# A change to a kernel

A Trainium2 kernel in raw Bass. Each change is traced through the code before it is run; then its result is given, and at the end why.

## The kernel

This version passes the check below. Parts that the changes do not touch are left out, as marked.

~~~python
from contextlib import ExitStack
import concourse.bass as bass
from concourse import mybir
def conditional_residual_mlps(
    nc: bass.Bass,
    x: bass.AP,
    language: bass.AP,
    kind: bass.AP,
    W1: bass.AP,
    b1: bass.AP,
    W2: bass.AP,
    b2: bass.AP,
# ... lines 13 to 22 left out
):
    f32 = mybir.dt.float32
    f32r = mybir.dt.float32r
    i32 = mybir.dt.int32
    ALU = mybir.AluOpType
    ACT = mybir.ActivationFunctionType
    AX = mybir.AxisListType
    B, S, D = x.shape
    L, _, A = W1.shape
    E, _, F = expert_wi.shape
    SH = share_wi.shape[0]
    T = gate_vecs.shape[0]
    G = SH + 1
    P = 128
    HB = P // A
    NH = B // HB
    HT = HB * S
    FC = F // P
    M = SH + E
# ... lines 42 to 62 stand in the diff
            return ctx.enter_context(nc.sbuf_tensor(name, shape, dt))
        def sem(name):
            return ctx.enter_context(nc.semaphore(name))
        x_in = sb("x_in", [P, B, D])
        lang_p = sb("lang_p", [P, B], i32)
        kind_p = sb("kind_p", [P, B], i32)
# ... lines 69 to 75 left out
        w_raw = sb("w_raw", [P, 2, M, F])
# ... lines 77 to 85 left out
        hbd = sb("hbd", [P, NH, HT])
        xT_beta = sb("xT_beta", [P, B * S])
        z = sb("z", [P, B, D])
        stats = sb("stats", [P, B, 6])
        mv = sb("mv", [P, B, 2])
        minus_half = sb("minus_half", [P, PAIR])
# ... lines 92 to 99 stand in the diff
        hl = sb("hl", [P, NBUF, HT], f32r)
        mix = sb("mix", [P, G, B * S])
        gq = sb("gq", [P, T, E])
# ... lines 103 to 110 stand in the diff
        gsum = sb("gsum", [P, NH, HB])
        grec = sb("grec", [P, NH, HB])
        g = sb("g", [P, NH, HB, G])
        prod = sb("prod", [P, G, S])
        prod2 = sb("prod2", [P, G // 2, S])
        prod1 = sb("prod1", [P, PAIR, S])
        comb = sb("comb", [P, B, S])
        last = sb("last", [P, HB, S])
        o_sb = sb("o_sb", [P, B, D])
        bank = [ctx.enter_context(nc.psum_tensor(f"bank{n}", [P, 512], f32)) for n in range(8)]
        h_ps = bank[0:NBUF]
        b1_ps = bank[1]
        cols_ps = bank[0]
        acc = bank[3:5]
        xt_ps = [bank[5], bank[3]]
        w1_ps = bank[6]
        y_ps = [bank[7], bank[5]]
        zt_ps = [bank[1:3], [bank[6], bank[5]]]
# ... lines 129 to 142 stand in the diff
        s_langno = sem("s_langno")
        s_zero = sem("s_zero")
# ... lines 145 to 158 left out
        s_z = sem("s_z")
        s_zt = sem("s_zt")
# ... lines 161 to 168 stand in the diff
        s_mm2 = sem("s_mm2")
        s_out = sem("s_out")
# ... lines 171 to 177 stand in the diff
        s_gd = sem("s_gd")
        s_ge = sem("s_ge")
        s_g = sem("s_g")
        s_comb = sem("s_comb")
        s_ot = sem("s_ot")
        s_o = sem("s_o")
        s_store = sem("s_store")
        s_last = sem("s_last")
        s_part = sem("s_part")
        s_dve = sem("s_dve")
        s_pool = sem("s_pool")
        def half(h):
            return slice(h * HB, (h + 1) * HB)
        def cols(h):
            return slice(h * HT, (h + 1) * HT)
        def seq(b):
            return slice(b * S, (b + 1) * S)
        def pair(n):
# ... lines 196 to 214 stand in the diff
            for j in js:
                lang = engine.value_load(lang_p[0:1, h * HB + j:h * HB + j + 1], min_val=0, max_val=L - 1)
                engine.dma_start(W1s[:, h * HB + j, :],
                                 W1[bass.ds(lang, 1), :, :].rearrange("l d a -> (l d) a")).then_inc(s_w1[h], 16)
                langs.append(lang)
            for j, lang in zip(js, langs):
                engine.dma_start(W2s[A * j:A * j + A, h, :],
                                 W2[bass.ds(lang, 1), :, :].rearrange("l a d -> (l a) d")).then_inc(s_w2[h], 16)
        @block.sync
# ... lines 224 to 249 stand in the diff
        def _(pool):
            chain = [0]
            def link(ins):
                chain[0] += 1
                ins.then_inc(s_pool, 1)
# ... lines 255 to 260 stand in the diff
            pool.dma_start(par_l[:, 1, :], gamma).then_inc(s_gb, 16)
# ... lines 262 to 305 stand in the diff
            link(nc.gpsimd.tensor_tensor(prod[:, :, :].rearrange("p (i b) s -> p i b s", i=2),
                                         mix[:, 0:2, pair(n)].rearrange("p i (b s) -> p i b s", s=S),
                                         g[:, 1, j, 0:2].rearrange("p b i -> p i b").unsqueeze(3)
                                         .to_broadcast([P, 2, PAIR, S]), ALU.mult))
            link(nc.gpsimd.tensor_tensor(prod2[:, :, :], prod[:, 0:2, :], prod[:, 2:4, :], ALU.add))
            link(nc.gpsimd.tensor_tensor(prod1[:, :, :], prod2[:, :, :],
                                         x1T[:, pair(n)].rearrange("p (b s) -> p b s", s=S), ALU.add))
            pool.wait_ge(s_out, reads_until(LAST - 1))
            link(nc.gpsimd.tensor_tensor(prod[:, 0:2, :], mix[:, 2, pair(n)].rearrange("p (b s) -> p b s", s=S),
                                         g[:, 1, j, 2:3].to_broadcast([P, PAIR, S]), ALU.mult))
            nc.gpsimd.tensor_tensor(comb[:, b, :], prod1[:, :, :], prod[:, 0:2, :], ALU.add).then_inc(s_part, 1)
        @block.scalar
        def _(act):
            act.wait_ge(s_one, 1)
            nc.scalar.activation(one[:, 1:2], one[:, 0:1], ACT.Exp)
            act.dma_start(b1_l[:, :, :], b1.rearrange("l (r a) -> l r a", r=1).to_broadcast([L, HB, A])).then_inc(s_b1in, 16)
# ... lines 322 to 324 left out
            act.dma_start(x_in[:, half(1), :], x[half(1), :, :].rearrange("b s d -> s b d")).then_inc(s_x[1], 16)
# ... lines 326 to 331 left out
            def adapter_relu(h, js):
# ... lines 333 to 335 left out
                for j in js:
                    rows = slice(A * j, A * j + A)
                    nc.scalar.activation(hbd[rows, h, seq(j)], w1_ps[rows, seq(j)], ACT.Relu,
# ... lines 339 to 357 stand in the diff
                if r == GATE_RUN:
                    dst, src = dst[:, :, 0], src[:, :, 0]
                nc.scalar.activation(dst, src, ACT.Copy).then_inc(s_out, 1)
            def gate_exp(h):
                act.wait_ge(s_gd, h + 1)
                nc.scalar.activation(ge[:, h, :, :], ge[:, h, :, :], ACT.Exp).then_inc(s_ge, 1)
            def last_term(b):
# ... lines 365 to 371 stand in the diff
            adapter_relu(0, (0, 1))
            add_beta(0)
            act.wait_ge(s_gvq, 1)
            nc.scalar.activation(gq[:, :, :], gq[:, :, :], ACT.Exp).then_inc(s_gve, 1)
            act.wait_ge(s_xt, 2)
            nc.scalar.activation(xT[:, cols(1)], xt_ps[1][:, :], ACT.Copy).then_inc(s_xtc, 1)
# ... lines 378 to 380 left out
            weights_high(0, 1)
            weights_high(1, 0)
            for u, (r, c) in enumerate(UNITS):
                hidden_high(u)
                if u == 0:
# ... lines 386 to 402 stand in the diff
                last_term(b)
            result(2)
        @block.vector
        def _(dve):
            chain = [0]
            def link(ins):
                chain[0] += 1
                ins.then_inc(s_dve, 1)
                dve.wait_ge(s_dve, chain[0])
# ... lines 412 to 414 left out
            nc.vector.memset(ones[:, :], 1.0).then_inc(s_ones, 1)
            dve.wait_ge(s_lang, 16)
# ... lines 417 to 422 stand in the diff
                for j in js:
                    rows = slice(A * j, A * j + A)
                    nc.vector.tensor_scalar(hbd[rows, h, seq(j)], w1_ps[rows, seq(j)],
                                            cols_c[rows, 0, h * HB + j:h * HB + j + 1], 0.0, ALU.add,
                                            ALU.max).then_inc(s_h0a[h], 1)
            def norm_stats(n):
                h = n // 2
                dve.wait_ge(s_y, h + 1)
                for b in range(n * PAIR, (n + 1) * PAIR):
                    nc.vector.bn_stats(stats[:, b, :], y_ps[h][:, seq(b - h * HB)]).then_inc(s_stat, 1)
                for b in range(n * PAIR, (n + 1) * PAIR):
                    dve.wait_ge(s_stat, b + 1)
                    nc.vector.bn_aggr(mv[:, b, :], stats[:, b, :]).then_inc(s_mv, 1)
            def norm_apply(n):
                h = n // 2
                dve.wait_ge(s_rstd, n + 1)
                for b in range(n * PAIR, (n + 1) * PAIR):
                    dve.wait_ge(s_mv, b + 1)
                    nc.vector.tensor_scalar(z[:, b, :], y_ps[h][:, seq(b - h * HB)], mv[:, b, 0:1], rstd[:, b:b + 1],
                                            ALU.subtract, ALU.mult).then_inc(s_z, 1)
            def x1_transposed(n):
                h, k = divmod(n, 2)
                dve.wait_ge(s_zt, n + 1)
                dve.wait_ge(s_xb, PAIR * (n + 1))
                for i in range(PAIR):
                    b = n * PAIR + i
                    ins = nc.vector.scalar_tensor_tensor(out=x1T[:, seq(b)], in0=zt_ps[h][k][:, seq(i)],
                                                         scalar=cols_c[:, 1, b:b + 1], in1=xT_beta[:, seq(b)],
                                                         op0=ALU.mult, op1=ALU.add)
# ... lines 452 to 483 stand in the diff
                                               in0=gh_ps[:, 0:HB].unsqueeze(2).to_broadcast([P, HB, G]), scalar=0.0,
                                               in1=gw2[:, :].unsqueeze(1).to_broadcast([P, HB, G]), op0=ALU.max,
                                               op1=ALU.mult).then_inc(s_gp, 1)
            def gate_shift(h):
# ... lines 488 to 490 left out
                nc.vector.tensor_tensor(ge[:, h, :, :], logits, gmax[:, h, :].unsqueeze(2).to_broadcast([P, HB, G]),
                                        ALU.subtract).then_inc(s_gd, 1)
            def gate_weights(h):
# ... lines 494 to 496 left out
                nc.vector.tensor_tensor(g[:, h, :, :], ge[:, h, :, :], grec[:, h, :].unsqueeze(2).to_broadcast([P, HB, G]),
                                        ALU.mult).then_inc(s_g, 1)
                dve.wait_ge(s_g, h + 1)
            done = {}
            def mixture_term(i, b):
                if b in done:
# ... lines 503 to 509 stand in the diff
                    ins.then_inc(s_comb, 1)
                else:
                    chain[0] += 1
                    ins.then_inc(s_dve, 1)
                    done[b] = chain[0]
            dve.wait_ge(s_cols, 1)
# ... lines 516 to 524 stand in the diff
            dve.wait_ge(s_gv, 16)
            link(nc.vector.tensor_scalar(gv[:, :, :], gv[:, :, :], 10.0, None, ALU.mult))
            link(nc.vector.tensor_reduce(gm[:, :], gv[:, :, :], AX.X, ALU.max))
            nc.vector.tensor_tensor(gq[:, :, :], gv[:, :, :], gm[:, :].unsqueeze(2).to_broadcast([P, T, E]),
                                    ALU.subtract).then_inc(s_gvq, 1)
# ... lines 530 to 534 left out
            x1_transposed(0)
            x1_transposed(1)
            x1_low(0)
            x1_low(1)
            weights_low(0, 1)
# ... lines 540 to 576 stand in the diff
            dve.wait_ge(s_o, PAIRS - 1)
            nc.vector.tensor_copy(o_sb[:, B - PAIR:B, :].rearrange("p b d -> p (b d)"),
                                  t_ps[PAIRS - 1][:, 0:PAIR * S]).then_inc(s_o, 1)
        @block.tensor
        def _(pe):
# ... lines 582 to 609 left out
            def transpose_z(n):
                h, k = divmod(n, 2)
                pe.wait_ge(s_z, PAIR * (n + 1))
                if n == 2:
                    pe.wait_ge(s_h0a[1], HB)
                for i in range(PAIR):
                    mm = nc.tensor.transpose(zt_ps[h][k][:, seq(i)], z[:, n * PAIR + i, :], ident[:, :])
# ... lines 617 to 655 stand in the diff
                                          start=(i == 0), stop=(i == G - 1))
                mm.then_inc(s_ga, 1)
            def gate_logits(h):
                pe.wait_ge(s_gp, h + 1)
# ... lines 660 to 668 stand in the diff
                        mm = nc.tensor.matmul(dst, last[:, b - HB, :], ident[:, :], start=False, stop=True)
                    else:
                        mm = nc.tensor.transpose(dst, comb[:, b, :], ident[:, :])
                mm.then_inc(s_ot, 1)
# ... lines 673 to 703 left out
            for u, (r, c) in enumerate(UNITS):
                if u + AHEAD < len(UNITS):
                    first_product(u + AHEAD)
                for h in range(NH):
# ... lines 708 to 725 stand in the diff
        'L0_cond_beta', 'L1_cond_expert_wi', 'L1_cond_expert_wo', 'L1_cond_share_wi', 'L1_cond_share_wo',
        'L1_cond_gate_vecs', 'L1_cond_gate_w1', 'L1_cond_gate_w2']
def kernel(**inputs):
# ... lines 729 to 738 left out
    shape = inputs['x'].shape
    args.append(nc.dram_tensor("out_0_dram", shape, _mybir.dt.from_np(_np.dtype('float32')),
                               kind="ExternalOutput").ap())
# ... lines 742 to 744 left out
~~~

## The check

Each version is built for the chip and then run in the instruction-level simulator with its race detector on. The run must end, and the outputs must be finite and agree with the reference within bounds. A version can fail by a data race, a semaphore race, a deadlock, NaN or inf, wrong values, a read of memory that it has not written, or a refusal by the build. The simulator fills memory that was never written with NaN and refuses most reads of bytes that still belong to an earlier tile.

## Change 1, to the kernel above

~~~diff
--- before.py
+++ after.py
@@ -42,21 +42,30 @@
     EPS = 1e-5
     assert S == P and D == P and HT == 512 and E == T + 1 and NH == 2 and FC == 4
     ALL, PARTS = None, (0, 1)
-    RUNS = ([(0, m, ALL) for m in range(M)] + [(1, m, ALL) for m in range(SH, M)]
-            + [(1, m, part) for part in PARTS for m in range(SH)])
+    EXTRA, BASE, PR = 2, B, B // 2
+    SLOTS = EXTRA + BASE
+    RUNS = ([("shared", 0, m, ALL) for m in range(SH)]
+            + [("extra", x) for x in range(EXTRA)] + [("base", k) for k in range(BASE)]
+            + [("shared", 1, m, part) for part in PARTS for m in range(SH)])
+    SETS, RING = SH + SLOTS, M - SH
     UNITS = [(r, c) for r in range(len(RUNS)) for c in range(FC)]
+    FIRST_SLOT, END_SLOT = SH, SH + SLOTS
     LAST = len(RUNS) - 1
     GATE_RUN = LAST - SH
-    HALF_RUNS = M
     WARM, WARM_A = 8, 2
     NBUF = 3
     AHEAD = NBUF - 1
     PAIR = 2
     PAIRS = B // PAIR
-    GATES = [HALF_RUNS * FC + 3, (GATE_RUN + 1) * FC + 1]
+    GATES = [END_SLOT * FC + 5, (GATE_RUN + 1) * FC + 1]
+    BY_POOL = (0, 1)
     LAST_BY_ACT = (HB, HB + 1)
-    MIXTURE_AT = [(4, 0, HB), (5, 0, HB + 1), (6, 1, HB), (7, 1, HB + 1), (9, 2, HB), (10, 2, HB + 1)]
-    RESULTS = [10, 14]
+    MIXTURE_AT = [[(4 + i, i % G, b) for b in (2, 3) for i in range(G * (b - 2), G * (b - 1))],
+                  [(4, 0, HB), (5, 0, HB + 1), (6, 1, HB), (7, 1, HB + 1), (9, 2, HB), (10, 2, HB + 1)]]
+    HIGH_AT = {1: [(2, 0)], 2: [(2, 1)], 4: [(3, 0)], 5: [(3, 1)], 6: [(4, 0)], 7: [(4, 1)], 10: [(5, 0)], 11: [(5, 1)]}
+    for w in range(SH + 3, SETS):
+        HIGH_AT.update({(w - 3) * FC + 1: [(w, 0)], (w - 3) * FC + 3: [(w, 1)]})
+    RESULTS = {16: 1, 18: 0}
     ctx = ExitStack()
     with ctx:
         def sb(name, shape, dt=f32):
@@ -92,8 +101,9 @@
         ve = sb("ve", [P, B])
         rstd = sb("rstd", [P, B])
         x1T = sb("x1T", [P, B * S])
-        x1h = sb("x1h", [P, B * S], f32r)
-        x1l = sb("x1l", [P, B * S], f32r)
+        x1hl = sb("x1hl", [P, B, 2, S], f32r)
+        xs = sb("xs", [P, B, 2, S], f32r)
+        xe = sb("xe", [P, EXTRA, 2, S], f32r)
         wh = sb("wh", [P, 2, M, F], f32r)
         wl = sb("wl", [P, 2, M, F], f32r)
         hh = sb("hh", [P, NBUF, HT], f32r)
@@ -103,8 +113,27 @@
         gm = sb("gm", [P, T])
         gs = sb("gs", [P, T])
         kind_f = sb("kind_f", [P, B])
-        wt = sb("wt", [P, 2, T, B])
-        wexp = sb("wexp", [P, E, B])
+        seq_no = sb("seq_no", [P, B])
+        key = sb("key", [P, B])
+        sq = sb("sq", [P, B, B])
+        sq2 = sb("sq2", [P, B, B])
+        rank = sb("rank", [P, B])
+        ts = sb("ts", [P, PR, 2])
+        pd = sb("pd", [P, PR])
+        tri = sb("tri", [P, PR, PR])
+        before = sb("before", [P, PR])
+        xr = sb("xr", [P, EXTRA, PR])
+        xm = sb("xm", [P, EXTRA, PR])
+        xu = sb("xu", [P, EXTRA, PR])
+        xw = sb("xw", [P, EXTRA, PR])
+        N_TAB = 2 * B + 2 * EXTRA
+        tab = sb("tab", [P, N_TAB])
+        tab_i = sb("tab_i", [P, N_TAB], i32)
+        code = sb("code", [P, 2 * B + EXTRA * PR])
+        picked = sb("picked", [P, 2 * T, 2 * B + EXTRA * PR])
+        wslot = sb("wslot", [P, 2 * B + EXTRA * PR])
+        es = sb("es", [P, B, S])
+        ex = sb("ex", [P, EXTRA, S])
         gprod = sb("gprod", [P, NH, HB, G])
         gmax = sb("gmax", [P, NH, HB])
         ge = sb("ge", [P, NH, HB, G])
@@ -129,14 +158,14 @@
         gh_ps = bank[6]
         gl_ps = gh_ps[:, P:]
         last_acc = bank[7]
-        t_ps = [bank[5], bank[7], bank[0], bank[1]]
+        t_ps = [bank[5], bank[5], bank[0], bank[1]]
         s_lang, s_kind, s_b1in, s_par, s_gv, s_gate = (
             sem(n) for n in ("s_lang", "s_kind", "s_b1in", "s_par", "s_gv", "s_gate"))
         s_x = [sem(f"s_x_half{h}") for h in range(NH)]
         s_w1 = [sem(f"s_w1_half{h}") for h in range(NH)]
         s_w2 = [sem(f"s_w2_half{h}") for h in range(NH)]
-        s_wi = [sem(f"s_wi{m}") for m in range(M)]
-        s_wo = [sem(f"s_wo{m}") for m in range(M)]
+        s_wi = [sem(f"s_wi{w}") for w in range(SETS)]
+        s_wo = [sem(f"s_wo{w}") for w in range(SETS)]
         s_ident = sem("s_ident")
         s_gb = sem("s_gb")
         s_ones = sem("s_ones")
@@ -161,8 +190,8 @@
         s_x1 = sem("s_x1")
         s_x1h = sem("s_x1h")
         s_x1l = sem("s_x1l")
-        s_wh = [sem(f"s_wh{m}") for m in range(M)]
-        s_wl = [sem(f"s_wl{m}") for m in range(M)]
+        s_wh = [sem(f"s_wh{w}") for w in range(SETS)]
+        s_wl = [sem(f"s_wl{w}") for w in range(SETS)]
         s_mm1 = sem("s_mm1")
         s_hh = sem("s_hh")
         s_hl = sem("s_hl")
@@ -171,7 +200,13 @@
         s_gvq = sem("s_gvq")
         s_gve = sem("s_gve")
         s_gvp = sem("s_gvp")
-        s_wexp = sem("s_wexp")
+        s_seqno = sem("s_seqno")
+        s_tab = sem("s_tab")
+        s_wslot = sem("s_wslot")
+        s_xs = sem("s_xs")
+        s_xe = sem("s_xe")
+        s_es = sem("s_es")
+        s_ret = sem("s_ret")
         s_ga = sem("s_ga")
         s_gp = sem("s_gp")
         s_gl = sem("s_gl")
@@ -196,19 +231,40 @@
             return slice(n * PAIR * S, (n + 1) * PAIR * S)
         def on_all(row):
             return row.rearrange("(a b) -> a b", a=1).to_broadcast([P, B])
-        READS = [1 if m < SH else HB for _, m, _ in RUNS]
+        READS = [2 if run[0] == "base" else 1 for run in RUNS]
         def reads_until(r):
             return sum(READS[:r + 1])
+        def set_of(r):
+            return RUNS[r][2] if RUNS[r][0] == "shared" else r - FIRST_SLOT + SH
+        def buf(w):
+            return w if w < SH else SH + (w - SH) % RING
+        def freed(w):
+            return (FIRST_SLOT + w - SH - RING + 1) * FC
         def tokens(row, part):
             if part is ALL:
                 return row
             n = S // len(PARTS)
             return row.rearrange("p (s t) -> p s t", t=S)[:, :, part * n:(part + 1) * n]
-        def packed(row, part):
-            return row if part is ALL else row[:, 0:HT // len(PARTS)].rearrange("p (s t) -> p s t", s=HB)
+        def packed(row, r):
+            run = RUNS[r]
+            if run[0] == "shared":
+                return row if run[3] is ALL else row[:, 0:HT // len(PARTS)].rearrange("p (s t) -> p s t", s=HB)
+            return row[:, 0:S] if run[0] == "extra" else row[:, 0:2 * S].rearrange("p (s t) -> p s t", s=2)
+        def x_of(r, lo):
+            run = RUNS[r]
+            if run[0] == "extra":
+                return xe[:, run[1], lo, :]
+            if run[0] == "base":
+                return xs[:, run[1] // 2 * 2:run[1] // 2 * 2 + 2, lo, :]
+            _, h, m, part = run
+            n = S // len(PARTS)
+            return x1hl[:, half(h), lo, slice(0, S) if part is ALL else slice(part * n, (part + 1) * n)]
         def acc_of(r):
-            h, m, part = RUNS[r]
+            if RUNS[r][0] != "shared":
+                return packed(acc[r % 2][:, :], r)
+            _, h, m, part = RUNS[r]
             return tokens((last_acc if part is not ALL and m == SH - 1 else acc[r % 2])[:, :], part)
+        results = list(RESULTS.values()) + list(range(len(RESULTS), PAIRS))
         block = ctx.enter_context(nc.Block())
         def load_adapters(engine, h, js):
             langs = []
@@ -224,26 +280,55 @@
         def _(sp):
             sp.dma_start(lang_p[:, :], on_all(language)).then_inc(s_lang, 16)
             sp.dma_start(x_in[:, half(0), :], x[half(0), :, :].rearrange("b s d -> s b d")).then_inc(s_x[0], 16)
-            def load_wi(m):
-                src = share_wi[m, :, :] if m < SH else expert_wi[m - SH, :, :]
-                sp.dma_start(w_raw[:, 0, m, :], src).then_inc(s_wi[m], 16)
-            def load_wo(m):
-                src = share_wo[m, :, :] if m < SH else expert_wo[m - SH, :, :]
-                sp.dma_start(w_raw[:, 1, m, :].rearrange("p (c d) -> p c d", d=D),
-                             src.rearrange("(c p) d -> p c d", p=P)).then_inc(s_wo[m], 16)
-            load_wi(0)
+            sp.dma_start(kind_p[:, :], on_all(kind)).then_inc(s_kind, 16)
+            def load_wi(w, src):
+                if w >= SH + RING:
+                    sp.wait_ge(s_wl[w - RING], 2)
+                sp.dma_start(w_raw[:, 0, buf(w), :], src).then_inc(s_wi[w], 16)
+            def load_wo(w, src):
+                sp.dma_start(w_raw[:, 1, buf(w), :].rearrange("p (c d) -> p c d", d=D),
+                             src.rearrange("(c p) d -> p c d", p=P)).then_inc(s_wo[w], 16)
+            def table(n, top):
+                return sp.value_load(tab_i[0:1, n:n + 1], min_val=0, max_val=top)
+            def load_slot(k):
+                e = table(2 * B + k if k < EXTRA else B + k - EXTRA, E - 1)
+                load_wi(SH + k, expert_wi[bass.ds(e, 1), :, :].rearrange("e d f -> (e d) f"))
+                load_wo(SH + k, expert_wo[bass.ds(e, 1), :, :].rearrange("e f d -> (e f) d"))
+            def put_back(p, order):
+                sp.wait_ge(s_es, p + 1)
+                for i in range(2):
+                    sp.dma_start(mix[:, 0, :].rearrange("p (b s) -> p b s", s=S)[:, bass.ds(order[2 * p + i], 1), :],
+                                 es[:, 2 * p + i:2 * p + i + 1, :]).then_inc(s_ret, 16)
+            load_wi(0, share_wi[0, :, :])
             sp.wait_ge(s_lang, 16)
             load_adapters(sp, 0, (0, 1))
             load_adapters(sp, 1, range(HB))
-            load_wo(0)
-            for m in range(1, M):
-                load_wi(m)
-                load_wo(m)
+            load_wo(0, share_wo[0, :, :])
+            for m in range(1, SH):
+                load_wi(m, share_wi[m, :, :])
+                load_wo(m, share_wo[m, :, :])
+            sp.wait_ge(s_tab, 1)
+            for k in range(RING):
+                load_slot(k)
             sp.dma_start(gw1[:, :, :], gate_w1.rearrange("(i p) d -> p i d", p=P)).then_inc(s_gate, 16)
             sp.dma_start(gw2[:, :], gate_w2).then_inc(s_gate, 16)
-            for n in range(PAIRS):
+            extras = [table(2 * B + EXTRA + k, B - 1) for k in range(EXTRA)]
+            order = [table(n, B - 1) for n in range(B)]
+            sp.wait_ge(s_x1h, PAIRS)
+            sp.wait_ge(s_x1l, PAIRS)
+            for k, b in enumerate(extras):
+                sp.dma_start(xe[:, k:k + 1, :, :].bitcast(f32), x1hl[:, :, :, :].bitcast(f32)[:, bass.ds(b, 1), :, :]).then_inc(s_xe, 16)
+            for n, b in enumerate(order):
+                sp.dma_start(xs[:, n:n + 1, :, :].bitcast(f32), x1hl[:, :, :, :].bitcast(f32)[:, bass.ds(b, 1), :, :]).then_inc(s_xs, 16)
+            for k in range(RING, SLOTS):
+                load_slot(k)
+                if k - RING < PR - 1:
+                    put_back(k - RING, order) if k - RING < PR - 2 else None
+            for p in range(PR - 2, PR):
+                put_back(p, order)
+            for i, n in enumerate(list(RESULTS.values()) + list(range(len(RESULTS), PAIRS))):
                 b = slice(n * PAIR, (n + 1) * PAIR)
-                sp.wait_ge(s_o, n + 1)
+                sp.wait_ge(s_o, i + 1)
                 sp.dma_start(out[b, :, :].rearrange("b s d -> s b d"), o_sb[:, b, :]).then_inc(s_store, 16)
             sp.wait_ge(s_store, 16 * PAIRS)
         @block.gpsimd
@@ -255,6 +340,8 @@
                 pool.wait_ge(s_pool, chain[0])
             nc.gpsimd.iota(lang_no[:, :], pattern=[[0, 1]], base=0, channel_multiplier=1,
                            allow_small_or_imprecise_dtypes=True).then_inc(s_langno, 1)
+            nc.gpsimd.iota(seq_no[:, :], pattern=[[1, B]], base=0, channel_multiplier=0,
+                           allow_small_or_imprecise_dtypes=True).then_inc(s_seqno, 1)
             link(nc.gpsimd.memset(ident[:, :], 0.0))
             nc.gpsimd.affine_select(out=ident[:, :], in_=ident[:, :], compare_op=ALU.not_equal, fill=1.0,
                                     base=0, pattern=[[-1, P]], channel_multiplier=1).then_inc(s_ident, 1)
@@ -262,44 +349,32 @@
             pool.dma_start(par_l[:, 2, :], beta).then_inc(s_gb, 16)
             pool.dma_start(gv[:, :, :].rearrange("p t e -> p (t e)"),
                            gate_vecs.rearrange("(o t) e -> o (t e)", o=1).to_broadcast([P, T * E])).then_inc(s_gv, 16)
-            pool.dma_start(kind_p[:, :], on_all(kind)).then_inc(s_kind, 16)
             link(nc.gpsimd.memset(minus_half[:, :], -0.5))
             def inverse_deviation(n):
                 pool.wait_ge(s_mv, PAIR * (n + 1))
                 b = slice(n * PAIR, (n + 1) * PAIR)
                 link(nc.gpsimd.tensor_scalar(ve[:, b], mv[:, b, 1], EPS, None, ALU.add))
                 nc.gpsimd.tensor_tensor(rstd[:, b], ve[:, b], minus_half[:, :], ALU.pow).then_inc(s_rstd, 1)
-            def weights_low(m, ks=(0, 1)):
+            def weights_low(w, ks=(0, 1)):
                 for k in ks:
-                    pool.wait_ge(s_wh[m], k + 1)
-                    nc.gpsimd.tensor_tensor(wl[:, k, m, :], w_raw[:, k, m, :], wh[:, k, m, :].bitcast(f32),
-                                            ALU.subtract).then_inc(s_wl[m], 1)
+                    pool.wait_ge(s_wh[w], k + 1)
+                    nc.gpsimd.tensor_tensor(wl[:, k, buf(w), :], w_raw[:, k, buf(w), :],
+                                            wh[:, k, buf(w), :].bitcast(f32), ALU.subtract).then_inc(s_wl[w], 1)
             inverse_deviation(0)
             inverse_deviation(1)
             weights_low(1, (1,))
-            weights_low(2)
-            weights_low(3)
-            pool.wait_ge(s_kind, 16)
-            link(nc.gpsimd.tensor_copy(kind_f[:, :], kind_p[:, :]))
-            pool.wait_ge(s_gvp, 1)
-            for k in range(2):
-                for t in range(T):
-                    dst = wexp[:, E - 1 if k else 0, :] if t == (T - 1) * k else wt[:, k, t, :]
-                    link(nc.gpsimd.tensor_scalar(dst, kind_f[:, :], float(t), gq[:, t, t + k:t + k + 1],
-                                                 ALU.is_equal, ALU.mult))
-            nc.gpsimd.tensor_tensor(wexp[:, 1:E - 1, :], wt[:, 0, 1:T, :], wt[:, 1, 0:T - 1, :],
-                                    ALU.add).then_inc(s_wexp, 1)
             inverse_deviation(2)
             inverse_deviation(3)
-            for m in range(4, M):
-                weights_low(m)
+            weights_low(2)
+            for w in range(SH, SETS):
+                weights_low(w)
             pool.wait_ge(s_g, 1)
-            for b in range(HB):
+            for b in BY_POOL:
                 link(nc.gpsimd.tensor_tensor(prod[:, :, :], mix[:, :, seq(b)],
                                              g[:, 0, b, :].unsqueeze(2).to_broadcast([P, G, S]), ALU.mult))
                 link(nc.gpsimd.tensor_tensor(prod2[:, :, :], prod[:, 0:2, :], prod[:, 2:4, :], ALU.add))
                 link(nc.gpsimd.tensor_tensor(prod1[:, 0, :], prod2[:, 0, :], prod2[:, 1, :], ALU.add))
-                nc.gpsimd.tensor_tensor(comb[:, b, :], prod1[:, 0, :], x1T[:, seq(b)], ALU.add).then_inc(s_comb, 1)
+                nc.gpsimd.tensor_tensor(comb[:, b, :], prod1[:, 0, :], x1T[:, seq(b)], ALU.add).then_inc(s_part, 1)
             pool.wait_ge(s_g, 2)
             n, b, j = PAIRS - 1, slice(B - PAIR, B), slice(HB - PAIR, HB)
             pool.wait_ge(s_out, reads_until(LAST - 2))
@@ -339,19 +414,22 @@
                                          bias=cols_c[rows, 0, h * HB + j:h * HB + j + 1]).then_inc(s_h0a[h], 1)
             def x1_high(n):
                 act.wait_ge(s_x1, n + 1)
-                nc.scalar.activation(x1h[:, pair(n)], x1T[:, pair(n)], ACT.Copy).then_inc(s_x1h, 1)
-            def weights_high(m, k):
-                act.wait_ge((s_wi, s_wo)[k][m], 16)
-                nc.scalar.activation(wh[:, k, m, :], w_raw[:, k, m, :], ACT.Copy).then_inc(s_wh[m], 1)
+                nc.scalar.activation(x1hl[:, n * PAIR:(n + 1) * PAIR, 0, :],
+                                     x1T[:, pair(n)].rearrange("p (b s) -> p b s", s=S), ACT.Copy).then_inc(s_x1h, 1)
+            def weights_high(w, k):
+                act.wait_ge((s_wi, s_wo)[k][w], 16)
+                if w >= SH + RING:
+                    act.wait_ge(s_mm2, freed(w))
+                nc.scalar.activation(wh[:, k, buf(w), :], w_raw[:, k, buf(w), :], ACT.Copy).then_inc(s_wh[w], 1)
             def hidden_high(u):
                 act.wait_ge(s_mm1, u + 1)
                 if u >= NBUF:
                     act.wait_ge(s_mm2, u - NBUF + 1)
-                part = RUNS[UNITS[u][0]][2]
-                nc.scalar.activation(packed(hh[:, u % NBUF, :], part), packed(h_ps[u % NBUF][:, :], part),
+                r = UNITS[u][0]
+                nc.scalar.activation(packed(hh[:, u % NBUF, :], r), packed(h_ps[u % NBUF][:, :], r),
                                      ACT.Relu).then_inc(s_hh, 1)
             def shared_output(r):
-                h, m, part = RUNS[r]
+                _, h, m, part = RUNS[r]
                 act.wait_ge(s_mm2, (r + 1) * FC)
                 act.wait_ge(s_out, reads_until(r - 1)) if r else None
                 dst, src = tokens(mix[:, 1 + m, cols(h)], part), acc_of(r)
@@ -365,7 +443,7 @@
                 nc.scalar.activation(last[:, b - HB, :], last_acc[:, seq(b - HB)], ACT.Copy,
                                      scale=g[:, 1, b - HB, G - 1:G]).then_inc(s_last, 1)
             def result(n):
-                act.wait_ge(s_ot, n + 1)
+                act.wait_ge(s_ot, results.index(n) + 1)
                 nc.scalar.activation(o_sb[:, n * PAIR:(n + 1) * PAIR, :].rearrange("p b d -> p (b d)"),
                                      t_ps[n][:, 0:PAIR * S], ACT.Copy).then_inc(s_o, 1)
             weights_high(0, 0)
@@ -386,17 +464,17 @@
                     weights_high(1, 1)
                 if u in (2, 3):
                     add_beta(1, (2 * u - 4, 2 * u - 3))
-                if u in (16, 17):
-                    x1_high(u - 14)
-                if r < M - 2 and c in (1, 2):
-                    weights_high(r + 2, c - 1)
-                if r and RUNS[r - 1][1] < SH and c == (2 if RUNS[r - 1][2] is ALL else 1):
+                if u in (8, 9):
+                    x1_high(u - 6)
+                for w, k in HIGH_AT.get(u, ()):
+                    weights_high(w, k)
+                if r and RUNS[r - 1][0] == "shared" and c == (2 if r <= FIRST_SLOT else 1):
                     shared_output(r - 1)
                 for h in range(NH):
                     if u == GATES[h] + 3:
                         gate_exp(h)
-                if u - AHEAD - GATES[0] in RESULTS:
-                    result(RESULTS.index(u - AHEAD - GATES[0]))
+                if u - GATES[0] in RESULTS:
+                    result(RESULTS[u - GATES[0]])
             act.wait_ge(s_g, 2)
             act.wait_ge(s_mm2, len(UNITS))
             for b in LAST_BY_ACT:
@@ -417,6 +495,66 @@
             link(nc.vector.tensor_copy(lang_f[:, :], lang_p[0:L, :]))
             dve.wait_ge(s_langno, 1)
             nc.vector.tensor_scalar(onehot[:, :], lang_f[:, :], lang_no[:, :], None, ALU.is_equal).then_inc(s_onehot, 1)
+            def tt(dst, a, b, op):
+                link(nc.vector.tensor_tensor(dst, a, b, op))
+            def stt(dst, a, scalar, b, op0, op1):
+                link(nc.vector.scalar_tensor_tensor(out=dst, in0=a, scalar=scalar, in1=b, op0=op0, op1=op1))
+            def total(dst, src):
+                link(nc.vector.tensor_reduce(dst, src, AX.X, ALU.add))
+            def across(v, n):
+                return v.unsqueeze(1).to_broadcast([P, n, v.shape[1]])
+            def down(v, n):
+                return v.unsqueeze(2).to_broadcast([P, v.shape[1], n])
+            no_p, no_x = seq_no[:, 0:PR], seq_no[:, 0:EXTRA]
+            lower, upper = ts[:, :, 0], ts[:, :, 1]
+            t_order, t_base = tab[:, 0:B], tab[:, B:2 * B]
+            t_extra, t_extra_seq = tab[:, 2 * B:2 * B + EXTRA], tab[:, 2 * B + EXTRA:]
+            def sort_by_type():
+                dve.wait_ge(s_kind, 16)
+                dve.wait_ge(s_seqno, 1)
+                link(nc.vector.tensor_copy(kind_f[:, :], kind_p[:, :]))
+                stt(key[:, :], kind_f[:, :], float(B), seq_no[:, :], ALU.mult, ALU.add)
+                tt(sq[:, :, :], across(key[:, :], B), down(key[:, :], B), ALU.is_lt)
+                total(rank[:, :], sq[:, :, :])
+                tt(sq[:, :, :], across(rank[:, :], B), down(seq_no[:, :], B), ALU.is_equal)
+                tt(sq2[:, :, :], sq[:, :, :], across(seq_no[:, :], B), ALU.mult)
+                total(t_order, sq2[:, :, :])
+                tt(sq[:, :, :], sq[:, :, :], across(kind_f[:, :], B), ALU.mult)
+                total(ts[:, :, :].rearrange("p n i -> p (n i)"), sq[:, :, :])
+            def slot_tables():
+                tt(t_base.rearrange("p (n i) -> p n i", i=2), down(lower, 2), across(seq_no[:, 0:2], PR), ALU.add)
+                tt(pd[:, :], upper, lower, ALU.subtract)
+                tt(tri[:, :, :], across(no_p, PR), down(no_p, PR), ALU.is_lt)
+                tt(tri[:, :, :], tri[:, :, :], across(pd[:, :], PR), ALU.mult)
+                total(before[:, :], tri[:, :, :])
+                tt(xr[:, :, :], down(no_x, PR), across(before[:, :], EXTRA), ALU.subtract)
+            def extra_tables():
+                tt(xm[:, :, :], xr[:, :, :], across(pd[:, :], EXTRA), ALU.is_lt)
+                stt(xm[:, :, :], xr[:, :, :], 0.0, xm[:, :, :], ALU.is_ge, ALU.mult)
+                stt(xu[:, :, :], xr[:, :, :], 2.0, across(lower, EXTRA), ALU.add, ALU.add)
+                tt(xw[:, :, :], xu[:, :, :], xm[:, :, :], ALU.mult)
+                total(t_extra, xw[:, :, :])
+            def extra_tables_2():
+                tt(xw[:, :, :], xm[:, :, :], across(t_order.rearrange("p (n i) -> p n i", i=2)[:, :, 1], EXTRA), ALU.mult)
+                total(t_extra_seq, xw[:, :, :])
+                nc.vector.tensor_copy(tab_i[:, :], tab[:, :]).then_inc(s_tab, 1)
+            def slot_weights():
+                base, extra = code[:, 0:2 * B], code[:, 2 * B:]
+                for e in range(2):
+                    stt(base.rearrange("p (n e j) -> p n e j", e=2, j=2)[:, :, e, :], ts[:, :, :], float(E),
+                        down(t_base.rearrange("p (n e) -> p n e", e=2)[:, :, e], 2), ALU.mult, ALU.add)
+                stt(extra.rearrange("p (x n) -> p x n", n=PR), across(upper, EXTRA), float(E), xu[:, :, :],
+                    ALU.mult, ALU.add)
+            def slot_weights_2():
+                dve.wait_ge(s_gvp, 1)
+                for t in range(T):
+                    for k in range(2):
+                        ins = nc.vector.tensor_scalar(picked[:, 2 * t + k, :], code[:, :], float(t * E + t + k),
+                                                      gq[:, t, t + k:t + k + 1], ALU.is_equal, ALU.mult)
+                link(ins)
+                total(wslot[:, :], picked[:, :, :].rearrange("p n c -> p c n"))
+                nc.vector.tensor_tensor(wslot[:, 2 * B:], wslot[:, 2 * B:], xm[:, :, :].rearrange("p x n -> p (x n)"),
+                                        ALU.mult).then_inc(s_wslot, 1)
             def adapter_relu(h, js):
                 dve.wait_ge(s_h0, h + 1)
                 dve.wait_ge(s_zero, 1)
@@ -452,32 +590,46 @@
                 ins.then_inc(s_x1, 1)
             def x1_low(n):
                 dve.wait_ge(s_x1h, n + 1)
-                nc.vector.tensor_tensor(x1l[:, pair(n)], x1T[:, pair(n)], x1h[:, pair(n)].bitcast(f32),
-                                        ALU.subtract).then_inc(s_x1l, 1)
+                b = slice(n * PAIR, (n + 1) * PAIR)
+                nc.vector.tensor_tensor(x1hl[:, b, 1, :], x1T[:, pair(n)].rearrange("p (b s) -> p b s", s=S),
+                                        x1hl[:, b, 0, :].bitcast(f32), ALU.subtract).then_inc(s_x1l, 1)
             def weights_low(m, k):
                 dve.wait_ge(s_wh[m], k + 1)
                 nc.vector.tensor_tensor(wl[:, k, m, :], w_raw[:, k, m, :], wh[:, k, m, :].bitcast(f32),
                                         ALU.subtract).then_inc(s_wl[m], 1)
             def hidden_low(u):
                 dve.wait_ge(s_hh, u + 1)
-                part = RUNS[UNITS[u][0]][2]
-                nc.vector.scalar_tensor_tensor(out=packed(hl[:, u % NBUF, :], part),
-                                               in0=packed(h_ps[u % NBUF][:, :], part), scalar=0.0,
-                                               in1=packed(hh[:, u % NBUF, :].bitcast(f32), part), op0=ALU.max,
+                r = UNITS[u][0]
+                nc.vector.scalar_tensor_tensor(out=packed(hl[:, u % NBUF, :], r),
+                                               in0=packed(h_ps[u % NBUF][:, :], r), scalar=0.0,
+                                               in1=packed(hh[:, u % NBUF, :].bitcast(f32), r), op0=ALU.max,
                                                op1=ALU.subtract).then_inc(s_hl, 1)
-            def expert_output(r, j):
-                h, m, _ = RUNS[r]
-                b = h * HB + j
-                dst, src, w = mix[:, 0, seq(b)], acc[r % 2][:, seq(j)], wexp[:, m - SH, b:b + 1]
-                if j == 0:
-                    dve.wait_ge(s_mm2, (r + 1) * FC)
-                    dve.wait_ge(s_out, reads_until(r - 1)) if r else None
-                if m == SH:
-                    dve.wait_ge(s_wexp, 1)
-                    nc.vector.tensor_scalar(dst, src, w, None, ALU.mult).then_inc(s_out, 1)
-                else:
-                    nc.vector.scalar_tensor_tensor(out=dst, in0=src, scalar=w, in1=dst, op0=ALU.mult,
-                                                   op1=ALU.add).then_inc(s_out, 1)
+            def slot_output(r):
+                dve.wait_ge(s_mm2, (r + 1) * FC)
+                dve.wait_ge(s_out, reads_until(r - 1))
+                kind_of, k = RUNS[r]
+                if kind_of == "extra":
+                    nc.vector.tensor_copy(ex[:, k, :], acc_of(r)).then_inc(s_out, 1)
+                    return
+                dve.wait_ge(s_wslot, 1)
+                p, i = divmod(k, 2)
+                for j in range(2):
+                    w, src, dst = wslot[:, 4 * p + 2 * i + j:4 * p + 2 * i + j + 1], acc_of(r)[:, j, :], es[:, 2 * p + j, :]
+                    if i == 0:
+                        ins = nc.vector.tensor_scalar(dst, src, w, None, ALU.mult)
+                    else:
+                        ins = nc.vector.scalar_tensor_tensor(out=dst, in0=src, scalar=w, in1=dst, op0=ALU.mult,
+                                                             op1=ALU.add)
+                    ins.then_inc(s_out, 1)
+                if i == 1:
+                    dve.wait_ge(s_out, reads_until(r))
+                    for x in range(EXTRA):
+                        n = 2 * B + x * PR + p
+                        ins = nc.vector.scalar_tensor_tensor(out=dst, in0=ex[:, x, :], scalar=wslot[:, n:n + 1],
+                                                             in1=dst, op0=ALU.mult, op1=ALU.add)
+                        if x < EXTRA - 1:
+                            link(ins)
+                    ins.then_inc(s_es, 1)
             def gate_products(h):
                 dve.wait_ge(s_ga, h + 1)
                 nc.vector.scalar_tensor_tensor(out=gprod[:, h, :, :],
@@ -503,7 +655,7 @@
                     dve.wait_ge(s_dve, done[b])
                 h, j = divmod(b, HB)
                 ins = nc.vector.scalar_tensor_tensor(
-                    out=comb[:, b, :], in0=mix[:, i, seq(b)] if i < G - 1 else last_acc[:, seq(j)],
+                    out=comb[:, b, :], in0=mix[:, i, seq(b)] if h == 0 or i < G - 1 else last_acc[:, seq(j)],
                     scalar=g[:, h, j, i:i + 1], in1=comb[:, b, :] if i else x1T[:, seq(b)],
                     op0=ALU.mult, op1=ALU.add)
                 if i == G - 1 or (i == G - 2 and b in LAST_BY_ACT):
@@ -516,9 +668,11 @@
             nc.vector.tensor_copy(cols_c[:, 0, :], b1_ps[:, 0:B]).then_inc(s_colsc, 1)
             dve.wait_ge(s_xt, 1)
             nc.vector.tensor_copy(xT[:, cols(0)], xt_ps[0][:, :]).then_inc(s_xtc, 1)
-            weights_low(0, 0)
+            sort_by_type()
             dve.wait_ge(s_colsc, 1)
             adapter_relu(0, (2, 3))
+            weights_low(0, 0)
+            slot_tables()
             dve.wait_ge(s_cols, 2)
             nc.vector.tensor_copy(cols_c[:, 1:3, :].rearrange("p n b -> p (n b)"),
                                   cols_ps[:, 0:2 * B]).then_inc(s_colsc, 1)
@@ -540,37 +694,44 @@
             weights_low(1, 0)
             for u, (r, c) in enumerate(UNITS):
                 hidden_low(u)
+                if u == 0:
+                    extra_tables()
+                if u == 1:
+                    extra_tables_2()
+                if u in (2, 3):
+                    norm_stats(u)
+                if u == 6:
+                    slot_weights()
+                if u == 9:
+                    slot_weights_2()
+                if u in (4, 5):
+                    norm_apply(u - 2)
                 if u in (7, 8):
-                    norm_stats(u - 5)
-                if u in (10, 11):
-                    norm_apply(u - 8)
-                if u in (14, 15):
-                    x1_transposed(u - 12)
-                if u in (17, 18):
-                    x1_low(u - 15)
-                if u == 5:
+                    x1_transposed(u - 5)
+                if u in (9, 10):
+                    x1_low(u - 7)
+                if u == 3:
                     dve.wait_ge(s_gve, 1)
                     link(nc.vector.tensor_reduce(gs[:, :], gq[:, :, :], AX.X, ALU.add))
                     link(nc.vector.reciprocal(gm[:, :], gs[:, :]))
                     nc.vector.tensor_tensor(gq[:, :, :], gq[:, :, :], gm[:, :].unsqueeze(2).to_broadcast([P, T, E]),
                                             ALU.mult).then_inc(s_gvp, 1)
-                if r and RUNS[r - 1][1] >= SH:
-                    for j in {1: (0, 1), 2: (2, 3)}.get(c, ()) if RUNS[r][2] is ALL else {1: (0,), 2: (1,), 3: (2, 3)}.get(c, ()):
-                        expert_output(r - 1, j)
+                if r and RUNS[r - 1][0] != "shared" and c == 1:
+                    slot_output(r - 1)
                 for h in range(NH):
                     if u == GATES[h] + 2:
                         gate_products(h)
                         gate_shift(h)
                     if u == GATES[h] + 3:
                         gate_weights(h)
-                for at, i, b in MIXTURE_AT:
-                    if u == GATES[1] + at:
-                        if i and b == HB:
-                            dve.wait_ge(s_out, reads_until(LAST - 3 + i))
-                        mixture_term(i, b)
+                    for at, i, b in MIXTURE_AT[h]:
+                        if u == GATES[h] + at:
+                            if h and i and b == HB:
+                                dve.wait_ge(s_out, reads_until(LAST - 3 + i))
+                            mixture_term(i, b)
             dve.wait_ge(s_mm2, len(UNITS))
             dve.wait_ge(s_last, len(LAST_BY_ACT))
-            dve.wait_ge(s_part, 1)
+            dve.wait_ge(s_part, len(BY_POOL) + 1)
             for b in range(B - PAIR, B):
                 mixture_term(G - 1, b)
             dve.wait_ge(s_ot, PAIRS)
@@ -617,39 +778,36 @@
                 mm.then_inc(s_zt, 1)
             def first_product(u):
                 r, c = UNITS[u]
-                h, m, part = RUNS[r]
-                first_of_half = c == 0 and r == h * HALF_RUNS
-                if c == 0 and h == 0:
-                    pe.wait_ge(s_wh[m], 1)
-                    pe.wait_ge(s_wl[m], 1)
-                if first_of_half:
-                    pe.wait_ge(s_x1h, 2 * (h + 1))
+                run, w = RUNS[r], set_of(r)
+                if c == 0 and r < END_SLOT:
+                    pe.wait_ge(s_wh[w], 1)
+                    pe.wait_ge(s_wl[w], 1)
+                reads = c == 0 and {("shared", 0, 0, ALL): (s_x1h, PAIRS // 2), ("extra", 0): (s_xe, 16 * EXTRA),
+                                    ("base", 0): (s_xs, 16 * B)}.get(run)
+                if reads:
+                    pe.wait_ge(*reads)
                 if u >= NBUF:
                     pe.wait_ge(s_hl, u - NBUF + 1)
-                dst, w = packed(h_ps[u % NBUF][:, :], part), slice(c * P, (c + 1) * P)
-                hi, lo = (tokens(v[:, cols(h)], part) for v in (x1h, x1l))
-                nc.tensor.matmul(dst, wh[:, 0, m, w], hi, start=True, stop=False)
-                nc.tensor.matmul(dst, wl[:, 0, m, w], hi, start=False, stop=False)
-                if first_of_half:
-                    pe.wait_ge(s_x1l, 2 * (h + 1))
-                nc.tensor.matmul(dst, wh[:, 0, m, w], lo, start=False, stop=True).then_inc(s_mm1, 1)
+                dst, chunk = packed(h_ps[u % NBUF][:, :], r), slice(c * P, (c + 1) * P)
+                nc.tensor.matmul(dst, wh[:, 0, buf(w), chunk], x_of(r, 0), start=True, stop=False)
+                nc.tensor.matmul(dst, wl[:, 0, buf(w), chunk], x_of(r, 0), start=False, stop=False)
+                if u == 0:
+                    pe.wait_ge(s_x1l, PAIRS // 2)
+                nc.tensor.matmul(dst, wh[:, 0, buf(w), chunk], x_of(r, 1), start=False, stop=True).then_inc(s_mm1, 1)
             def second_product(u):
                 r, c = UNITS[u]
-                h, m, part = RUNS[r]
-                dst, w = acc_of(r), slice(c * P, (c + 1) * P)
-                hi, lo = (packed(v[:, u % NBUF, :], part) for v in (hh, hl))
-                if c == 0 and h == 0:
-                    pe.wait_ge(s_wh[m], 2)
-                    pe.wait_ge(s_wl[m], 2)
+                w, dst, chunk = set_of(r), acc_of(r), slice(c * P, (c + 1) * P)
+                hi, lo = (packed(v[:, u % NBUF, :], r) for v in (hh, hl))
+                if c == 0 and r < END_SLOT:
+                    pe.wait_ge(s_wh[w], 2)
+                    pe.wait_ge(s_wl[w], 2)
                 pe.wait_ge(s_hh, u + 1)
                 if c == 0 and r >= 2:
                     pe.wait_ge(s_out, reads_until(r - 2))
-                if c == 0 and r == GATE_RUN:
-                    pe.wait_ge(s_o, 2)
-                nc.tensor.matmul(dst, wh[:, 1, m, w], hi, start=(c == 0), stop=False)
-                nc.tensor.matmul(dst, wl[:, 1, m, w], hi, start=False, stop=False)
+                nc.tensor.matmul(dst, wh[:, 1, buf(w), chunk], hi, start=(c == 0), stop=False)
+                nc.tensor.matmul(dst, wl[:, 1, buf(w), chunk], hi, start=False, stop=False)
                 pe.wait_ge(s_hl, u + 1)
-                nc.tensor.matmul(dst, wh[:, 1, m, w], lo, start=False, stop=(c == FC - 1)).then_inc(s_mm2, 1)
+                nc.tensor.matmul(dst, wh[:, 1, buf(w), chunk], lo, start=False, stop=(c == FC - 1)).then_inc(s_mm2, 1)
             def gate_hidden(h):
                 for i in range(G):
                     mm = nc.tensor.matmul(gh_ps[:, 0:HB], gw1[:, i, :], mix[:, i, cols(h)][:, 0:HT:S],
@@ -660,9 +818,14 @@
                 nc.tensor.matmul(gl_ps[:, 0:HB * G], ones[:, :], gprod[:, h, :, :].rearrange("p b g -> p (b g)"),
                                  start=True, stop=True).then_inc(s_gl, 1)
             def transpose_result(n):
+                if n < PAIRS // 2 and results.index(n):
+                    pe.wait_ge(s_o, results.index(n))
                 for i in range(PAIR):
                     b, dst = n * PAIR + i, t_ps[n][:, seq(i)]
-                    pe.wait_ge(s_comb, b + 1)
+                    if b in BY_POOL:
+                        pe.wait_ge(s_part, BY_POOL.index(b) + 1)
+                    else:
+                        pe.wait_ge(s_comb, b + 1 - len(BY_POOL))
                     if b in LAST_BY_ACT:
                         nc.tensor.matmul(dst, comb[:, b, :], ident[:, :], start=True, stop=False)
                         pe.wait_ge(s_last, b - HB + 1)
@@ -708,18 +871,19 @@
                     if u == GATES[h] + 1:
                         gate_logits(h)
                 second_product(u)
-                if u == 12:
+                if u == 5:
                     transpose_z(2)
                     transpose_z(3)
                 for h in range(NH):
                     if u == GATES[h]:
-                        pe.wait_ge(s_out, reads_until((HALF_RUNS - 1, GATE_RUN)[h]))
+                        pe.wait_ge(s_out, reads_until((END_SLOT - 1, GATE_RUN)[h]))
                         if h == 0:
                             pe.wait_ge(s_gate, 32)
                             pe.wait_ge(s_ones, 1)
+                            pe.wait_ge(s_ret, 16 * B)
                         gate_hidden(h)
                 if u - GATES[0] in RESULTS:
-                    transpose_result(RESULTS.index(u - GATES[0]))
+                    transpose_result(RESULTS[u - GATES[0]])
             for n in range(PAIRS // 2, PAIRS):
                 transpose_result(n)
 _INS = ['x', 'itok_B_0_8', 'itok_B_0_2', 'L0_cond_W1', 'L0_cond_b1', 'L0_cond_W2', 'L0_cond_b2', 'L0_cond_gamma',
~~~

### Trace

**Step 1. Hunks in order.**
- Constants: RUNS becomes shared, extra, base, shared-by-parts. SLOTS=EXTRA+B, SETS, RING=M-SH, GATES, MIXTURE_AT per half, HIGH_AT, RESULTS as a dict.
- SBUF: x1h/x1l become x1hl, with new xs, xe, sort tables, tab_i, wslot, es, ex. wt/wexp go.
- PSUM: t_ps[1] moves from bank 7 to bank 5.
- Semaphores: s_wi, s_wo, s_wh, s_wl are per set. New are s_seqno, s_tab, s_wslot, s_xs, s_xe, s_es, s_ret.
- Helpers: READS, set_of, buf, freed, packed, x_of, acc_of.
- SP: kind load, table-driven expert loads, gathers into xe/xs, put_back from es to mix[:,0].
- Pool: iota seq_no, weights_low over sets, BY_POOL mixtures on s_part.
- Activation: x1_high into x1hl, weights_high by HIGH_AT, result order.
- Vector: sort, tables, slot_output, moved norm steps, mixtures for b=2,3.
- PE: products by set, s_ret wait, result waits, transpose_z at u=5.

**Step 2. Numbers.** `HT == 512` with S=128 gives HB=4, and NH=2 gives B=8. The pool code reads prod2[:,0], prod2[:,1] and prod[:, 2:4], so G=4 and SH=3. Hence SLOTS=10, SETS=13, FIRST_SLOT=3, END_SLOT=13, 19 runs, 76 units, GATES=[57, 65], PR=4. Runs 0-2 are shared, 3-4 extra, 5-12 base k=0..7, 13-18 shared parts. In slots, set w equals run w. E is not printed. A sorted list of T types needs up to T-1 extras, and EXTRA=2 fits T=3, E=4, RING=4. Other values are tried in step 8.

**Step 3. Early half-1 chain.** Is anything moved ahead of its producer? norm_stats(2),(3) run at vector u=2,3, inverse_deviation(2),(3) follow on Pool, and norm_apply comes at u=4,5. PE `transpose_z(2)` after unit 5 waits `s_z` 6 and transpose_z(3) waits 8. Bank 5 is both y_ps[1] and zt_ps[1][1], but s_z=8 means every y read is over. x1_transposed at u=7,8, x1_high at 8,9 and x1_low at 9,10 follow. first_product(12) is issued in PE trip 10 and waits s_xe 32; SP issues those gathers after s_x1h and s_x1l reach 4. No cycle here. The half-1 y product sits in left-out lines before the loop.

**Step 4. Ring overwrites.** With RING=4, w=7 reuses buffer 3. `sp.wait_ge(s_wl[w - RING], 2)` covers w_raw, since both wl subtractions follow the wh copies. freed(7)=(3+7-3-4+1)*4=16, the end of run 3, covers wh, and wl through s_wh. Activation reaches weights_high(7,0) at u=(7-3)*4+1=17; hidden_high(17) has already waited s_mm2 15, and units 14-15 need only hh and hl of earlier trips. The reuse itself is sound.

**Step 5. Who feeds s_wi[8], and when?** SP program order:
~~~python
for k in range(RING, SLOTS):
    load_slot(k)
    if k - RING < PR - 1:
        put_back(k - RING, order) if k - RING < PR - 2 else None
~~~
k=4: load_slot(4) loads w=7, then put_back(0) executes `sp.wait_ge(s_es, p + 1)`, that is s_es ≥ 1. Only after this does k=5 issue the loads of w=8.

Who raises s_es? Only slot_output with `i == 1`. `p, i = divmod(k, 2)` makes the first such case base k=1, run 5+1=6. The vector loop calls it by `RUNS[r - 1][0] != "shared" and c == 1`, so at r=7, c=1: u=29. That trip opens with `hidden_low(u)`, which waits `s_hh` ≥ 30.

**Step 6. Does activation get to unit 29 without set 8?** HIGH_AT for w=8 gives u=(8-3)*4+1=21 for k=0 and 23 for k=1. At u=21 activation runs hidden_high(21), leaving s_hh heading to 22, then weights_high(8,0): `act.wait_ge((s_wi, s_wo)[k][w], 16)` on s_wi[8]. The sole incrementer is load_wi(8) on SP. Activation instructions after that wait are not reached, so s_hh stays at 22.

The cycle:
- activation at u=21 waits for s_wi[8];
- SP waits for s_es ≥ 1 ahead of that load;
- the vector engine stops at u=22 on s_hh ≥ 23, short of u=29;
- s_hh moves only through activation.

PE cannot break it either: second_product(22) waits s_hh 23. Every wait is unconditional and independent of data and timing.

**Step 7. Can SP pass put_back sooner?** s_es has no other increment. The conditional inside put_back's call skips only p=2; for p=0, 0 < 2, so it is called. load_slot(5) has no second issuer on another queue. The block stands.

**Step 8. Sensitivity to E.** E=5: the load after put_back(0) is k=6, w=9, needed at u=25, still before 29. E=6: put_back(0) is survivable, with w=10 needed at u=29 after hidden_high(29). put_back(1) needs base 3, run 8, slot_output at u=37, while the following w=11 is wanted at u=33: stuck. E=3: freed(6)=16 is awaited at activation u=13, and unit 15 then lacks hh: stuck too. Only E=7 and E=8 escape, which EXTRA=2 does not fit.

**Step 9. Remaining places.** s_comb order is b=2,3,4,5,6,7, and waits `b + 1 - len(BY_POOL)` give 1..6; agreed. s_part reaches 3, as the vector wait asks. Bank 5 is shared by results 1 (u=73) and 0 (u=75): transpose_result(0) waits s_o 1, so the copy-out precedes the overwrite. s_ret totals 8×16=128, matching PE's wait, and DVE/Pool reads of mix[:,0] follow through s_ga and s_g. slot_output's in-place es update waits s_out through reads_until(r) before the extra terms, and those are linked. Bank 7 no longer holds a result, so dropping the s_o 2 wait leaves no hazard.

**Step 10. Weighing.** No certain race or refusal was found in the printed lines before unit 21. The stop in steps 5-6 holds on every schedule: SP's second ring load stands behind a write-back whose data needs units that activation cannot reach without later ring weights. The forecast is a deadlock, met around unit 21.

Verdict before the run: it deadlocks (chance of passing: 4 in 100).

### Result

The version deadlocked.

~~~text
DeadlockException: Deadlock detected!
simulate(): machine quiescent with 45 timeline(s) still parked — deadlock:
  core 0 I-1275: parked on SemWait { wait: SyncWait { sync_type: semaphore, id: 190, ant_name: Some("s_hh"), wait_mode: sem_ge_imm, wait_value: Some(23), wait_reg: None }, receive_overhead_ns: 7 }
  core 0 I-1814: parked on SemWait { wait: SyncWait { sync_type: semaphore, id: 190, ant_name: Some("s_hh"), wait_mode: sem_ge_imm, wait_value: Some(23), wait_reg: None }, receive_overhead_ns: 29 }
[cut]
~~~

## Trying a fix

Step 6 found this cycle: both printed `s_hh` ≥ 23 waits fit activation stopped in trip 21 on `s_wi[8]`, whose load stands behind `put_back(0)`. `put_back` needs nothing before later ring loads; issuing all four after `load_slot(9)` also removes the second knot, at `put_back(1)`.

~~~diff
--- before.py
+++ after.py
@@ -323,7 +323,5 @@
             for k in range(RING, SLOTS):
                 load_slot(k)
-                if k - RING < PR - 1:
-                    put_back(k - RING, order) if k - RING < PR - 2 else None
-            for p in range(PR - 2, PR):
+            for p in range(PR):
                 put_back(p, order)
             for i, n in enumerate(list(RESULTS.values()) + list(range(len(RESULTS), PAIRS))):
~~~

Ring loads now wait only for `s_wl[w - RING]`, raised by earlier sets, so sets 7 to 12 arrive without `s_es`. Each pair has its own columns of `es`, so a late write-back loses nothing, and PE still waits for `s_ret` 128 at unit 57; the last `s_es` comes at unit 53. The `order` values stay live longer, but the gathers already hold them with `extras`. The main risk is a fault after unit 22 that the first stop hid. Chance of passing: 83 in 100.

The patched version passed the check.

The pass confirms the cure: SP reaches every ring load without `s_es`, and units after 22 hid no second fault. The patched version was not run on a chip. The write-backs of pairs 0 and 1 no longer stand between loads. By the unit numbers, with E=4, `put_back(0)` could follow `load_slot(6)` and `put_back(1)` `load_slot(8)`; no run tested that.

## Why change 1 failed

The deciding rule comes from the code: a queue's later load cannot pass its earlier wait. Before the change SP waited for no result of the experts ahead of a weight load: every set had its own buffer, the vector engine wrote `mix[:, 0]` itself, and the `s_o` waits came after the last load. A chip would hang as well, since the Trainium skill's page on debugging hangs counts unsatisfiable semaphore waits as a cause.

The trace in hindsight. The forecast was right. Steps 5 and 6 decided it, and both hold. Step 2 inferred E=4 because E is not printed. The result supports it: by step 8's own arithmetic, E=5 would have stopped at set 9 and unit 25, a wait for 27, and E=3 at a wait for 15. Step 3 relied on left-out lines for the half-1 product; its progress claim is supported, since the failing run went past unit 12. The trace named no second fault, and the pass of the patched version showed none, which also bears out step 9.

To carry over. When a blocking wait is placed between prefetch loads on one queue, compare the unit that satisfies the wait with the unit at which another engine needs the next load behind it.
